# A change to a kernel

A Trainium2 kernel in raw Bass. Each change is traced through the code before it is run; then its result is given, and at the end why.

## The inputs

The reference program's inputs, by name, type and shape:

~~~text
L0_attn_x: float32 [8, 1024, 256]
L0_attn_W_attn: float32 [768, 256]
L0_attn_b_attn: float32 [768]
L0_attn_W_proj: float32 [256, 256]
L0_attn_b_proj: float32 [256]
L0_attn_rel_emb: float32 [32, 16]
L0_ffn_in_proj_w: float32 [768, 256]
L0_ffn_in_proj_b: float32 [768]
L0_ffn_out_proj_w: float32 [256, 256]
L0_ffn_out_proj_b: float32 [256]
L0_ffn_ln1_g: float32 [256]
L0_ffn_ln1_b: float32 [256]
L0_ffn_ln2_g: float32 [256]
L0_ffn_ln2_b: float32 [256]
L0_ffn_wg: float32 [256, 8]
L0_ffn_w1: float32 [8, 256, 1024]
L0_ffn_b1: float32 [8, 1024]
L0_ffn_w2: float32 [8, 1024, 256]
L0_ffn_b2: float32 [8, 256]
~~~

## The kernel

This version passes the check below. Parts that the changes do not touch are left out, as marked.

~~~python
from contextlib import ExitStack
import numpy as np
import concourse.bass as bass
from concourse import mybir
F32 = mybir.dt.float32
BF16 = mybir.dt.bfloat16
I32 = mybir.dt.int32
U32 = mybir.dt.uint32
ALU = mybir.AluOpType
ACT = mybir.ActivationFunctionType
AX = mybir.AxisListType
P = 128
B, T, C = 8, 1024, 256
S = B * T
KB = C // P
TILES = S // P
GT = 4
GW = GT * P
NG = TILES // GT
EPS = 1e-5
FH = 4
FD = C // FH
NE = 8
# ... lines 24 to 27 left out
HG = 4
# ... lines 29 to 39 left out
class Core:
# ... lines 41 to 44 left out
    def keep(self, name, shape, dt=F32):
        return self.ctx.enter_context(self.nc.sbuf_tensor(name, shape, dt))
class Phase(ExitStack):
    def __init__(self, core, name):
        super().__init__()
        self.core, self.name, self.sems = core, name, []
    def sb(self, name, shape, dt=F32):
        return self.enter_context(self.core.nc.sbuf_tensor(f"{self.name}_{name}", shape, dt))
    def sem(self, name):
        sem = self.enter_context(self.core.nc.semaphore(f"{self.name}_{name}"))
        self.sems.append(sem)
        return sem
# ... lines 57 to 59 left out
    def _clear(self):
        for sem in self.sems:
            self.core.nc.gpsimd.sem_clear(sem)
        self.core.nc.all_engine_barrier()
def wait_apart(eng, sem, value):
    eng.wait_ge(sem, value)
    if not isinstance(value, int):
        eng.nop(nofuse=True)
def row_bcast(ap_1d, n):
    return bass.AP(tensor=ap_1d.tensor, offset=ap_1d.offset, ap=[[0, P], [1, n]])
# ... lines 70 to 77 left out
def under(g, k):
    return isinstance(g, int) and g < k
def over(ap, count, at):
    return ap.unsqueeze(at).to_broadcast(list(ap.shape[:at]) + [count] + list(ap.shape[at:]))
def prepare_constants(core, d, relrow, neard, neardT):
    nc = core.nc
    core.ident = core.keep("ident", [P, P])
    core.identb = core.keep("identb", [P, P], BF16)
    core.mask = core.keep("mask", [P, 4 * P], BF16)
    core.before = core.keep("before", [P, P])
    core.ones = core.keep("ones", [P, P])
    core.winT = core.keep("winT", [P, KB, 3 * C])
    core.woutT = core.keep("woutT", [P, KB, C])
    core.wattnT = core.keep("wattnT", [P, KB, 3 * C])
    core.wprojT = core.keep("wprojT", [P, KB, C])
    core.wg = core.keep("wg", [P, KB, NE])
    core.rows = {k: core.keep("row_" + k, [P, C]) for k in
                 ("ffn_v", "ffn_out", "ln1_g", "ln1_b", "ln2_g", "ln2_b", "attn_v", "proj")}
# ... lines 96 to 101 stand in the diff
        wraw = ph.sb("wraw", [P, 16, C])
        hankel = ph.sb("hankel", [P, 2 * AH, 2 * P])
        toeplitz = ph.sb("toeplitz", [P, 2 * AH, 2 * P])
        flip = ph.sb("flip", [P, P])
        embT = ph.sb("embT", [AH, NBUCKET])
# ... lines 107 to 112 left out
        s_w, s_emb, s_rows, s_line, s_near, s_neard, s_flip = (
            ph.sem(x) for x in ("w", "emb", "rows", "line", "near", "neard", "flip"))
        s_pool, s_dve, s_ident, s_tps, s_tsb, s_linesb = (
            ph.sem(x) for x in ("pool", "dve", "ident", "tps", "tsb", "linesb"))
# ... lines 117 to 119 left out
        for m in range(2):
            jobs.append((6 + m, core.woutT, m * P))
# ... lines 122 to 127 left out
        def _(sp):
            for k, (name, at, n) in enumerate((("L0_ffn_in_proj_w", 0, 6), ("L0_ffn_out_proj_w", 6, 2),
                                               ("L0_attn_W_attn", 8, 6), ("L0_attn_W_proj", 14, 2))):
                sp.dma_start(wraw[:, at:at + n, :], d[name].rearrange("(m p) c -> p m c", p=P)).then_inc(s_w, 16)
            sp.dma_start(core.wg[:, :, :], d["L0_ffn_wg"].rearrange("(k p) e -> p k e", p=P)).then_inc(s_rows, 16)
            for dst, src, n in (("ffn_v", d["L0_ffn_in_proj_b"][2 * C:3 * C], C), ("ffn_out", d["L0_ffn_out_proj_b"], C),
                                ("ln1_g", d["L0_ffn_ln1_g"], C), ("ln1_b", d["L0_ffn_ln1_b"], C),
                                ("ln2_g", d["L0_ffn_ln2_g"], C), ("ln2_b", d["L0_ffn_ln2_b"], C),
                                ("attn_v", d["L0_attn_b_attn"][2 * C:3 * C], C), ("proj", d["L0_attn_b_proj"], C)):
                sp.dma_start(core.rows[dst][:, :], row_bcast(src, n)).then_inc(s_rows, 16)
# ... lines 138 to 144 left out
            for way in range(2):
                for h in range(AH):
                    src = bass.AP(tensor=relrow.tensor, offset=(h * 2 + way) * 3 * P, ap=[[1, P], [1, 2 * P]])
# ... lines 148 to 157 left out
        def _(pool):
            nc.gpsimd.memset(core.ident[:, :], 0.0).then_inc(s_pool, 1)
            nc.gpsimd.memset(core.ones[:, :], 1.0).then_inc(s_pool, 1)
# ... lines 161 to 172 left out
        def _(dve):
            n = [0]
            def link(ins):
                n[0] += 1
                ins.then_inc(s_dve, 1)
# ... lines 178 to 231 left out
def prepare_experts(core, d, w12d, b12d):
    nc = core.nc
    FB = FF // P
    with Phase(core, "experts") as ph:
        w12 = ph.sb("w12", [P, KB, NE * C])
        b12 = ph.sb("b12", [P, NE * C])
        s_kept = ph.sem("kept")
# ... lines 239 to 244 left out
        s_w = [ph.sem("w0"), ph.sem("w1")]
        s_b2, s_b1, s_tps, s_tsb, s_w12ps, s_w12sb, s_b1w, s_b12ps, s_b12sb = (
            ph.sem(x) for x in ("b2", "b1", "tps", "tsb", "w12ps", "w12sb", "b1w", "b12ps", "b12sb"))
# ... lines 248 to 268 left out
        def _(pe):
            def body(e, u):
                half = e // 2 if isinstance(e, int) else None
                pe.wait_ge(s_w[u], (e - u) * 16 + 32)
                for q in range(4):
                    if not under(e, 1):
                        pe.wait_ge(s_tsb, e * 4 - 3 + q)
                    for fb in range(2 * q, 2 * q + 2):
                        for k in range(KB):
                            at = (fb % 2 * KB + k) * P
                            mm = nc.tensor.transpose(core.ps[:, q, at:at + P], w1[:, u, k, fb * P:(fb + 1) * P],
                                                     core.ident[:, :])
# ... lines 281 to 297 left out
        def copy_w1T(eng, copy, e, q):
# ... lines 299 to 301 left out
            copy(w1T[:, 2 * q:2 * q + 2, :], core.ps[:, q, :].rearrange("p (f c) -> p f c", f=2)).then_inc(s_tsb, 1)
        @block.scalar
        def _(act):
            def body(e, u):
                act.wait_ge(s_w12ps, e + 1)
                nc.scalar.copy(w12[:, :, bass.ds(e * C, C)],
# ... lines 308 to 310 left out
        def _(dve):
            dve.wait_ge(s_b1, 16 * NE)
            dve.wait_ge(s_b2, 16)
            def body(e, u):
                if not under(e, 1):
                    dve.wait_ge(s_b12ps, e)
                nc.vector.tensor_copy(b1w[:, :, :], b1T[:, bass.ds(e, 1), :].rearrange("p o f -> p (o f)")
                                      .unsqueeze(2).to_broadcast([P, FB, P])).then_inc(s_b1w, 1)
                for q in range(4):
                    copy_w1T(dve, nc.vector.tensor_copy, e, q)
                dve.wait_ge(s_b12ps, e + 1)
# ... lines 322 to 328 stand in the diff
    with Phase(core, name) as ph:
        xin = ph.sb("xin", [P, 2, GT, C])
        xres = ph.sb("xres", [P, 2, GT, C])
        xT = ph.sb("xT", [P, 2, KB, GW])
        qT = ph.sb("qT", [P, 2, 2, GW])
        kT = ph.sb("kT", [P, 2, FH, GW])
        vv = ph.sb("vv", [P, 2, GT, C])
        prob = ph.sb("prob", [P, 2, FH, P])
        probT = ph.sb("probT", [P, FH * P])
# ... lines 338 to 344 stand in the diff
        xst, xmv, xve, xrs = ph.sb("xst", [P, GT, 6]), ph.sb("xmv", [P, GT, 2]), ph.sb("xve", [P, GT]), ph.sb("xrs", [P, GT])
        yst, ymv, yve, yrs = ph.sb("yst", [P, GT, 6]), ph.sb("ymv", [P, GT, 2]), ph.sb("yve", [P, GT]), ph.sb("yrs", [P, GT])
        s_load = [ph.sem("load0"), ph.sem("load1")]
# ... lines 348 to 359 stand in the diff
        @block.sync
        def _(sp):
            def store(n, u):
                sp.wait_ge(s_y1, n + 1)
                sp.dma_start(y1g[:, bass.ds(n * GT * C, GT * C)], y1[:, u, :, :].rearrange(
                    "p t c -> p (t c)")).then_inc(s_store[u], 16)
            def body(n, u):
                if not under(n, 2):
                    sp.wait_ge(s_xres, n - 1)
                    sp.wait_ge(s_xTps, 2 * n - 2)
                sp.dma_start(xin[:, u, :, :].rearrange("p t c -> p (t c)"),
                             xg[:, bass.ds(n * GT * C, GT * C)]).then_inc(s_load[u], 16)
                if not under(n, 3):
                    store(n - 3, 1 - u)
            groups(sp, NG, 4, 0, body)
            for n in range(NG - 3, NG):
                store(n, n % 2)
            for u in range(2):
# ... lines 378 to 400 stand in the diff
                elif j == 2:
                    pe.wait_ge(s_qsb, 2 * n + 2)
                else:
                    pe.wait_ge(s_ksb, 2 * n + 1)
                for k in range(KB):
                    mm = nc.tensor.matmul(bank[QK], core.winT[:, k, j * P:(j + 1) * P], xT[:, u, k, :],
                                          start=(k == 0), stop=(k == KB - 1))
                mm.then_inc(s_qkps, 1)
            def project_v(n, u, h):
                if h == 0:
                    if not under(n, 2):
                        pe.wait_ge(s_res, 2 * (n - 1))
                    elif n == 1:
# ... lines 414 to 419 left out
                for t in (2 * h, 2 * h + 1):
                    for k in range(KB):
                        mm = nc.tensor.matmul(bank[VY][:, (t % 2) * C:(t % 2 + 1) * C], xT[:, u, k, t * P:(t + 1) * P],
                                              core.winT[:, k, 2 * C:3 * C], start=(k == 0), stop=(k == KB - 1))
                mm.then_inc(s_vps, 1)
            def scores(n, u, t):
                if t == 0:
# ... lines 427 to 435 stand in the diff
                                          skip_group_check=True)
                mm.then_inc(s_sps, 1)
            def transpose_p(n, t):
                pe.wait_ge(s_pn, 4 * n + t + 1)
                if not (under(n, 1) and t < 1):
                    pe.wait_ge(s_pTsb, 4 * n + t)
                for h in range(FH):
                    mm = nc.tensor.transpose(bank[PT][:, h * P:(h + 1) * P], prob[:, t % 2, h, :], core.ident[:, :])
                mm.then_inc(s_pTps, 1)
            def weigh_v(n, u, t):
# ... lines 446 to 449 left out
                for h in range(FH):
                    a = h % 2 * FD
                    mm = nc.tensor.matmul(bank[OO][a:a + FD, (h // 2) * P:(h // 2 + 1) * P],
# ... lines 453 to 455 left out
            def project_out(n, h, last):
# ... lines 457 to 459 left out
                elif h == 0:
                    pe.wait_ge(s_res, 2 * n)
                else:
                    pe.wait_ge(s_res, 2 * n + 1)
                for t in (2 * h, 2 * h + 1):
                    for k in range(KB):
# ... lines 466 to 495 stand in the diff
            project_v(0, 0, 1)
            pe.wait_ge(s_kz, 1)
            def body(n, u):
                prev, nxt, nxt2 = exist(n)
                scores(n, u, 0)
# ... lines 501 to 506 stand in the diff
                if nxt:
                    project_qk(n + 1, 1 - u, 1)
# ... lines 509 to 514 stand in the diff
                scores(n, u, 3)
                transpose_p(n, 2)
                if nxt:
                    project_qk(n + 1, 1 - u, 3)
                weigh_v(n, u, 2)
# ... lines 520 to 539 stand in the diff
                act.wait_ge(s_negm, 4 * n + t + 1)
                for h in range(FH):
                    ins = nc.scalar.activation(prob[:, t % 2, h, :], bank[SC[t % 2]][:, h * P:(h + 1) * P], ACT.Exp,
# ... lines 543 to 556 stand in the diff
                    r = slice(a * FD, (a + 1) * FD)
                    ins = nc.scalar.activation(kT[r, u, 2 * (j - 2) + a, :], bank[QK][r, :], ACT.Identity,
                                               bias=core.ffn_qk_b[r, j:j + 1], scale=1.0)
                ins.then_inc(s_ksb, 1)
            def o_out(n, t):
# ... lines 562 to 567 stand in the diff
            k_out(0, 0, 2)
            k_out(0, 0, 3)
            def body(n, u):
# ... lines 571 to 592 stand in the diff
                dve.wait_ge(s_load[u], (n - u) * 8 + 16)
                for t in range(GT):
                    ins = nc.vector.bn_stats(xst[:, t, :], xin[:, u, t, :])
                ins.then_inc(s_xst, 1)
                wait_apart(dve, s_xst, n + 1)
                for t in range(GT):
                    ins = nc.vector.bn_aggr(xmv[:, t, :], xst[:, t, :])
                ins.then_inc(s_xmv, 1)
                dve.wait_ge(s_xmv, n + 1)
                nc.vector.tensor_scalar(xve[:, :], xmv[:, :, 1], EPS, None, ALU.add).then_inc(s_xve, 1)
            def x_norm(n, u):
                dve.wait_ge(s_xrs, n + 1)
                for t in range(GT):
                    ins = nc.vector.tensor_scalar(xin[:, u, t, :], xin[:, u, t, :], xmv[:, t, 0:1], xrs[:, t:t + 1],
                                                  ALU.subtract, ALU.mult)
                ins.then_inc(s_xn, 1)
            def y_stats(n):
                dve.wait_ge(s_res, 2 * n + 2)
                for t in range(GT):
                    ins = nc.vector.bn_stats(yst[:, t, :], res[:, t, :])
                ins.then_inc(s_yst, 1)
                wait_apart(dve, s_yst, n + 1)
                for t in range(GT):
                    ins = nc.vector.bn_aggr(ymv[:, t, :], yst[:, t, :])
                ins.then_inc(s_ymv, 1)
                dve.wait_ge(s_ymv, n + 1)
                nc.vector.tensor_scalar(yve[:, :], ymv[:, :, 1], EPS, None, ALU.add).then_inc(s_yve, 1)
            def y_norm(n, u):
# ... lines 621 to 627 stand in the diff
                ins.then_inc(s_yn, 1)
            def maxima(n, t):
                dve.wait_ge(s_sps, 4 * n + t + 1)
                nc.vector.tensor_reduce(negm[:, t % 2, :], bank[SC[t % 2]].rearrange("p (h c) -> p h c", h=FH),
                                        AX.X, ALU.max, negate=True).then_inc(s_negm, 1)
            def normalise(n, t):
# ... lines 634 to 641 stand in the diff
            def q_out(n, u, j):
                dve.wait_ge(s_qkps, 4 * n + j + 1)
                nc.vector.tensor_scalar(qT[:, u, j, :], bank[QK], core.ffn_qk_b[:, j:j + 1], FD ** -0.5,
                                        ALU.add, ALU.mult).then_inc(s_qsb, 1)
            def v_out(n, u, h):
                dve.wait_ge(s_vps, 2 * n + h + 1)
                nc.vector.tensor_tensor(vv[:, u, 2 * h:2 * h + 2, :], bank[VY].rearrange("p (t c) -> p t c", t=2),
                                        over(core.rows["ffn_v"][:, :], 2, 1), ALU.add).then_inc(s_vsb, 1)
            def y_out(n, u, h):
                dve.wait_ge(s_yps, 2 * n + h + 1)
                dve.wait_ge(s_xres, n + 1)
# ... lines 653 to 662 stand in the diff
            q_out(0, 0, 0)
            q_out(0, 0, 1)
            v_out(0, 0, 0)
            v_out(0, 0, 1)
            def body(n, u):
                prev, nxt, nxt2 = exist(n)
# ... lines 669 to 671 left out
                if prev:
                    y_out(n - 1, 1 - u, 1)
# ... lines 674 to 677 left out
                if prev:
                    y_stats(n - 1)
                if nxt:
                    q_out(n + 1, 1 - u, 1)
                maxima(n, 2)
                pT_out(n, 1)
# ... lines 684 to 689 stand in the diff
                if nxt2:
                    x_stats(n + 2, u)
# ... lines 692 to 702 stand in the diff
            y_out(NG - 1, (NG - 1) % 2, 1)
            y_stats(NG - 1)
            y_norm(NG - 1, (NG - 1) % 2)
            logits_out(NG - 1)
        @block.gpsimd
        def _(pool):
            def x_rstd(n):
                pool.wait_ge(s_xve, n + 1)
# ... lines 711 to 716 stand in the diff
                nc.gpsimd.tensor_tensor(y1[:, u, :, :], y1[:, u, :, :], over(core.rows["ln1_g"][:, :], GT, 1),
                                        ALU.mult).then_inc(s_ymul, 1)
            def y_shift(n, u):
                pool.wait_ge(s_ymul, n + 1)
                nc.gpsimd.tensor_tensor(y1[:, u, :, :], y1[:, u, :, :], over(core.rows["ln1_b"][:, :], GT, 1),
                                        ALU.add).then_inc(s_y1, 1)
            def x_bias(n, u):
# ... lines 724 to 726 left out
                nc.gpsimd.tensor_tensor(xres[:, u, :, :], xin[:, u, :, :], over(core.rows["ffn_out"][:, :], GT, 1),
                                        ALU.add).then_inc(s_xres, 1)
# ... lines 729 to 731 left out
            def body(n, u):
                prev, nxt, nxt2 = exist(n)
                if prev:
# ... lines 735 to 737 left out
                if nxt2:
# ... lines 739 to 745 left out
def route_dispatch(core, name, logits, y1d, x, disp, sent):
    nc = core.nc
    RING = 8
    AT = 2 * C
    srcs = [a.rearrange("(p t) c -> p t c", p=P) for a in (y1d, x)]
    with Phase(core, name) as ph:
        def tile(n, *shape, dt=F32):
            return ph.sb(n, [P, *shape], dt)
        mx, se, first, keep, loc, rank, drop, dscan, t2, t3 = (tile(n, TILES) for n in (
            "mx", "se", "first", "keep", "loc", "rank", "drop", "dscan", "t2", "t3"))
# ... lines 756 to 763 left out
        s_dve, s_iota, s_dif, s_ex, s_rt, s_base, s_drt, s_dbase = (ph.sem(x) for x in (
# ... lines 765 to 767 left out
        gate, number = tile("gate", TILES), tile("number", TILES, dt=I32)
        s_load = [ph.sem(f"load{i}") for i in range(RING)]
        s_sent = core.indirect[0:RING]
        s_number, s_pad, s_cols = ph.sem("number"), ph.sem("pad"), ph.sem("cols")
        bank = [core.ps[:, i, :] for i in range(8)]
# ... lines 773 to 782 left out
        def _(pool):
# ... lines 784 to 787 left out
            for n in range(NG):
                pool.wait_ge(s_cols, n + 1)
# ... lines 790 to 800 left out
        def _(pe):
            pe.wait_ge(s_rt, 1)
            nc.tensor.matmul(bank[0][:, 0:NE], core.before[:, :], rowtot[:, 0:NE], start=True, stop=True)
            nc.tensor.matmul(bank[1][:, 0:NE], core.ones[:, :], rowtot[:, 0:NE], start=True, stop=True).then_inc(s_base, 1)
# ... lines 805 to 807 left out
        def _(dve):
            n = [0]
            def link(ins):
                n[0] += 1
                ins.then_inc(s_dve, 1)
                dve.wait_ge(s_dve, n[0])
            V = nc.vector
            link(V.tensor_reduce(mx[:, :], logits[:, :, :], AX.X, ALU.max))
            V.tensor_tensor(dif[:, :, :], logits[:, :, :], over(mx[:, :], NE, 2), ALU.subtract).then_inc(s_dif, 1)
# ... lines 817 to 867 left out
            for n in range(NG):
                q, rows = n % RING, slice(n * GT, (n + 1) * GT)
# ... lines 870 to 873 left out
                V.tensor_copy(ring[:, q, :, AT + 1].bitcast(I32), number[:, rows]).then_inc(s_cols, 1)
def experts(core, name, disp, w12d, b12d, out, base):
    nc = core.nc
    RING = 8
    AT = 2 * C
    rows = disp.rearrange("(g p t) c -> g p (t c)", p=P, t=GT)
    with Phase(core, name) as ph:
        w12 = ph.sb("w12", [P, KB, NE * C])
        b12 = ph.sb("b12", [P, NE * C])
        s_w = ph.sem("w")
        xs = ph.sb("xs", [P, RING, GT, AT + 8])
        xT = ph.sb("xT", [P, 2, KB, GW])
# ... lines 886 to 889 left out
        s_load = [ph.sem(f"load{r}") for r in range(RING)]
        s_sent = core.indirect[8:8 + RING]
        s_tps, s_tsb, s_zps, s_sum, s_st, s_mv, s_ve, s_sd, s_inv, s_rs, s_norm, s_scaled, s_fin = (ph.sem(x) for x in (
            "tps", "tsb", "zps", "sum", "st", "mv", "ve", "sd", "inv", "rs", "norm", "scaled", "fin"))
        bank = [core.ps[:, i, :] for i in range(8)]
        block = ph.block()
        @block.sync
        def _(sp):
            for n in range(NG):
# ... lines 899 to 901 left out
                sp.dma_start(xs[:, r, :, :].rearrange("p t c -> p (t c)"), rows[n, :, :]).then_inc(s_load[r], 16)
# ... lines 903 to 938 left out
        def _(act):
            def xT_out(n):
                for k in range(KB):
# ... lines 942 to 944 left out
                    nc.scalar.copy(xT[:, n % 2, k, :], bank[2 * (n % 2) + k]).then_inc(s_tsb, 1)
# ... lines 946 to 948 left out
            def normalise(n):
                r = n % RING
                act.wait_ge(s_rs, n + 1)
                for t in range(GT):
                    ins = nc.scalar.activation(res[:, r, t, :], res[:, r, t, :], ACT.Identity,
                                               bias=nb[:, n % 2, t:t + 1], scale=rs[:, n % 2, t:t + 1])
                ins.then_inc(s_norm, 1)
# ... lines 956 to 964 left out
        def _(dve):
            def sums(n):
                r = n % RING
                dve.wait_ge(s_load[r], 16 * (n // RING + 1))
                for h in range(2):
                    dve.wait_ge(s_zps, 2 * n + h + 1)
                    for t in (2 * h, 2 * h + 1):
                        ins = nc.vector.scalar_tensor_tensor(
                            out=res[:, r, t, :], in0=bank[4 + 2 * (n % 2) + h][:, (t % 2) * C:(t % 2 + 1) * C],
                            scalar=xs[:, r, t, AT:AT + 1], in1=xs[:, r, t, 0:C], op0=ALU.mult, op1=ALU.add)
                    ins.then_inc(s_sum, 1)
                dve.wait_ge(s_sum, 2 * n + 2)
                for t in range(GT):
                    ins = nc.vector.bn_stats(st[:, t, :], res[:, r, t, :])
                ins.then_inc(s_st, 1)
                dve.wait_ge(s_st, n + 1)
                for t in range(GT):
                    ins = nc.vector.bn_aggr(mv[:, n % 2, t, :], st[:, t, :])
                ins.then_inc(s_mv, 1)
                dve.wait_ge(s_mv, n + 1)
                nc.vector.tensor_scalar(ve[:, n % 2, :], mv[:, n % 2, :, 1], EPS, None, ALU.add).then_inc(s_ve, 1)
            def factors(n):
# ... lines 987 to 991 left out
                nc.vector.scalar_tensor_tensor(out=nb[:, n % 2, :], in0=mv[:, n % 2, :, 0], scalar=-1.0,
                                               in1=rs[:, n % 2, :], op0=ALU.mult, op1=ALU.mult).then_inc(s_rs, 1)
            def scale(n):
                r = n % RING
                dve.wait_ge(s_norm, n + 1)
                nc.vector.tensor_tensor(res[:, r, :, :], res[:, r, :, :], over(core.rows["ln2_g"][:, :], GT, 1),
                                        ALU.mult).then_inc(s_scaled, 1)
                dve.wait_ge(s_scaled, n + 1)
                nc.vector.tensor_tensor(res[:, r, :, :], res[:, r, :, :], xs[:, r, :, C:2 * C], ALU.add).then_inc(s_fin, 1)
# ... lines 1001 to 1019 left out
def attention_qkv(core, x, qd, kd, vall):
    nc = core.nc
    rows = x.rearrange("(g t p) c -> g p t c", p=P, t=GT)
    with Phase(core, "qkv") as ph:
        xin = ph.sb("xin", [P, 2, GT, C])
        xT = ph.sb("xT", [P, 2, KB, GW])
# ... lines 1026 to 1028 left out
        s_load = [ph.sem("load0"), ph.sem("load1")]
        s_store = [ph.sem(f"store{j}") for j in range(4)]
        (s_xst, s_xmv, s_xve, s_xrs, s_xn, s_tps, s_tsb0, s_tsb1, s_qkps, s_f, s_hi, s_r, s_mid, s_lo, s_vps, s_vsb) = (
            ph.sem(x) for x in ("xst", "xmv", "xve", "xrs", "xn", "tps", "tsb0", "tsb1", "qkps", "f", "hi", "r",
                                "mid", "lo", "vps", "vsb"))
        bank = [core.ps[:, i, :] for i in range(8)]
        QK, V = (2, 3, 6, 7), (4, 5)
# ... lines 1036 to 1093 left out
        def _(act):
            def xT_out(n, u):
                act.wait_ge(s_tps, 2 * n + 1)
                nc.scalar.copy(xT[:, u, 0, :], bank[0]).then_inc(s_tsb0, 1)
            def high(n, j):
# ... lines 1099 to 1101 left out
                nc.scalar.copy(part[:, j, 0, :], f[:, j, :]).then_inc(s_hi, 1)
            def middle(n, j):
                act.wait_ge(s_r, 4 * n + j + 1)
                nc.scalar.copy(part[:, j, 1, :], f[:, j, :]).then_inc(s_mid, 1)
# ... lines 1106 to 1119 left out
        def _(dve):
            def x_stats(n, u):
                dve.wait_ge(s_load[u], (n - u) * 8 + 16)
                for t in range(GT):
                    ins = nc.vector.bn_stats(xst[:, t, :], xin[:, u, t, :])
                ins.then_inc(s_xst, 1)
                wait_apart(dve, s_xst, n + 1)
                for t in range(GT):
                    ins = nc.vector.bn_aggr(xmv[:, t, :], xst[:, t, :])
                ins.then_inc(s_xmv, 1)
                dve.wait_ge(s_xmv, n + 1)
                nc.vector.tensor_scalar(xve[:, :], xmv[:, :, 1], EPS, None, ALU.add).then_inc(s_xve, 1)
            def x_norm(n, u):
                dve.wait_ge(s_xrs, n + 1)
                for t in range(GT):
                    ins = nc.vector.tensor_scalar(xin[:, u, t, :], xin[:, u, t, :], xmv[:, t, 0:1], xrs[:, t:t + 1],
# ... lines 1136 to 1161 left out
            def body(n, u):
                nxt, nxt2 = exist(n)
# ... lines 1164 to 1220 left out
def attention_core(core, qd, kd, neard, neardT, lowd, vall):
    nc = core.nc
    NU = B * NHG
    HALF = QB // 2
    HW = HALF * P
# ... lines 1226 to 1255 left out
    with Phase(core, "attn") as ph:
        qst = ph.sb("qst", [KROWS, 3, 2, HG, HW], BF16)
        kst = ph.sb("kst", [KROWS, 3, HG, T], BF16)
        bias = ph.sb("bias", [P, HG, T])
# ... lines 1260 to 1262 left out
        oT = ph.sb("oT", [P, HW])
# ... lines 1264 to 1267 left out
        rinv = ph.sb("rinv", [P, 2, HALF, HG])
        s_load = [ph.sem(f"load{i}") for i in range(3)]
        s_bT = [ph.sem(f"bT{i}") for i in range(3)]
        s_near = [ph.sem(f"near{hh}") for hh in range(HG)]
        s_part = [ph.sem("part0"), ph.sem("part1")]
        s_lowd = [ph.sem("lowd0"), ph.sem("lowd1")]
        s_row = [ph.sem("row0"), ph.sem("row1")]
        s_fin = [ph.sem("fin0"), ph.sem("fin1")]
        (s_vz, s_one, s_vb, s_bz, s_lz, s_S, s_low, s_lowT, s_chain, s_ST, s_exp, s_PV, s_Osb, s_Y, s_rinv,
         s_marked, s_seed) = (
            ph.sem(x) for x in ("vz", "one", "vb", "bz", "lz", "S", "low", "lowT", "chain", "ST", "exp", "PV", "Osb",
# ... lines 1279 to 1291 left out
        def _(sp):
# ... lines 1293 to 1314 left out
            def rows(n, u, half):
# ... lines 1316 to 1341 left out
        def _(pe):
# ... lines 1343 to 1354 left out
            def tile(n, u, t):
# ... lines 1356 to 1360 left out
                if near:
                    pe.wait_ge(s_seed, SEEDED[NT] * n + SEEDED[t + 1])
                elif not (under(n, 1) and t < 2):
                    pe.wait_ge(s_exp, NT * n + t - 1)
                at = 0
                for k, (hh, j, qb, nb) in enumerate(pieces):
                    x = (qb - half * HALF) * P
                    mm = nc.tensor.matmul(tbank[t % 2][:, at:at + nb * P], kst[:, u, hh, j * P:(j + 1) * P],
                                          qst[:, u, half, hh, x:x + nb * P], start=(k == 0 and not near), stop=False,
                                          skip_group_check=True)
                    at += nb * P
                mm.then_inc(s_ST, 1)
            def weigh_v(n, u, g):
                pe.wait_ge(s_exp, NT * n + FIRST[g + 1])
# ... lines 1375 to 1399 left out
            for i in range(2):
                nc.tensor.matmul(tbank[i], core.identb[:, :], core.mask[:, :], start=True, stop=True).then_inc(s_marked, 1)
# ... lines 1402 to 1422 left out
        def _(act):
            def seed(n, u, t):
                pieces = TILE[t][4]
                if t == 0:
                    act.wait_ge(s_bT[u], (n - u) * 64 // 3 + 64 if isinstance(n, int) else (n - u) // 3 * 64 + 64)
                if not (under(n, 1) and t < 2):
                    act.wait_ge(s_exp, NT * n + t - 1)
                near = biasT[:, u, pieces[0][0], :]
                if all(near_block(*p[1:3]) for p in pieces):
                    nc.scalar.copy(tbank[t % 2].rearrange("p (a c) -> p a c", a=2), over(near[:, 0:2 * P], 2, 1)
                                   ).then_inc(s_seed, 1)
                else:
                    nc.scalar.copy(tbank[t % 2][:, 3 * P:4 * P], bias[:, 0, 0:P])
                    nc.scalar.copy(tbank[t % 2][:, 0:3 * P], near).then_inc(s_seed, 1)
            def exps(n, u, t):
# ... lines 1438 to 1442 left out
                nc.scalar.activation(probT[:, g % 2, i, 0:w], tbank[t % 2][:, 0:w], ACT.Exp, scale=-1.0
                                     ).then_inc(s_exp, 1)
# ... lines 1445 to 1449 left out
            def copy_o(n, half):
# ... lines 1451 to 1453 left out
                nc.scalar.copy(oT[:, :], obank[half]).then_inc(s_Osb, 1)
# ... lines 1455 to 1468 left out
        def _(dve):
# ... lines 1470 to 1486 left out
            def finish(n, half):
                dve.wait_ge(s_Y, 2 * n + half + 1)
                turned = obank[half].rearrange("p (i h d) -> p i h d", i=HALF, h=HG)
                nc.vector.reciprocal(rinv[:, half, :, :], turned[:, :, :, AD]).then_inc(s_rinv, 1)
                dve.wait_ge(s_rinv, 2 * n + half + 1)
                nc.vector.tensor_tensor(
# ... lines 1493 to 1495 left out
                    over(rinv[:, half, :, :].rearrange("p i h -> p (i h)"), AD, 2), ALU.mult).then_inc(s_fin[half], 1)
            nc.vector.memset(bias[:, :, 0:T - 2 * P], 0.0).then_inc(s_bz, 1)
# ... lines 1498 to 1555 left out
def attention_out(core, x, vall, out):
    nc = core.nc
    rows, outs = (a.rearrange("(g t p) c -> g p t c", p=P, t=GT) for a in (x, out))
    with Phase(core, "proj") as ph:
# ... lines 1560 to 1562 left out
        s_load = [ph.sem("load0"), ph.sem("load1")]
        s_store = [ph.sem("store0"), ph.sem("store1")]
        s_y, s_xb, s_tps, s_tsb0, s_tsb1, s_ops, s_osb = (ph.sem(x) for x in (
            "y", "xb", "tps", "tsb0", "tsb1", "ops", "osb"))
        bank = [core.ps[:, i, :] for i in range(8)]
# ... lines 1568 to 1586 left out
        def _(pe):
# ... lines 1588 to 1598 left out
            def body(n, u):
                if not (isinstance(n, int) and n == NG - 1):
# ... lines 1601 to 1614 left out
        def _(act):
            def yT_out(n, u):
                act.wait_ge(s_tps, 2 * n + 1)
                nc.scalar.copy(yT[:, u, 0, :], bank[2 * u]).then_inc(s_tsb0, 1)
            yT_out(0, 0)
            def body(n, u):
                if not (isinstance(n, int) and n == NG - 1):
                    yT_out(n + 1, 1 - u)
                act.wait_ge(s_osb, 2 * n + 2)
                act.dma_start(outs[bass.ds(n, 1), :, :, :].rearrange("o p t c -> p (o t) c"),
# ... lines 1625 to 1629 left out
        def _(dve):
            def yT_out(n, u):
                dve.wait_ge(s_tps, 2 * n + 2)
                nc.vector.tensor_copy(yT[:, u, 1, :], bank[2 * u + 1]).then_inc(s_tsb1, 1)
            yT_out(0, 0)
            def body(n, u):
                if not (isinstance(n, int) and n == NG - 1):
                    yT_out(n + 1, 1 - u)
                dve.wait_ge(s_load[u], (n - u) * 8 + 16)
                nc.vector.tensor_tensor(xr[:, u, :, :], xr[:, u, :, :], over(core.rows["proj"][:, :], GT, 1),
                                        ALU.add).then_inc(s_xb, 1)
                dve.wait_ge(s_xb, n + 1)
                for h in range(2):
                    dve.wait_ge(s_ops, 2 * n + h + 1)
                    nc.vector.tensor_tensor(xr[:, u, 2 * h:2 * h + 2, :],
                                            bank[4 + h].rearrange("p (t c) -> p t c", t=2),
                                            xr[:, u, 2 * h:2 * h + 2, :], ALU.add).then_inc(s_osb, 1)
            groups(dve, NG, 2, 2, body)
# ... lines 1648 to 1654 stand in the diff
    def scratch(name, shape, dt=F32):
        return nc.dram_tensor(name, shape, dt, kind="Internal").ap()
    x = d["L0_attn_x"].rearrange("b t c -> (b t) c")
    y = out.rearrange("b t c -> (b t) c")
    x1, x2, y1d = (scratch(n, (S, C)) for n in ("x1", "x2", "y1d"))
# ... lines 1660 to 1666 left out
    with ExitStack() as ctx:
        core = Core(nc, ctx)
        prepare_constants(core, d, relrow, neard, neardT)
        prepare_experts(core, d, w12d, b12d)
        ffn(core, "ffn1", x, y1d, disp, w12d, b12d, x1, 0)
# ... lines 1672 to 1676 left out
        ffn(core, "ffn2", x2, y1d, disp, w12d, b12d, y, 1)
# ... lines 1678 to 1698 left out
~~~

## The check

Each version is built for the chip and then run in the instruction-level simulator with its race detector on. The run must end, and the outputs must be finite and agree with the reference within bounds. A version can fail by a data race, a semaphore race, a deadlock, NaN or inf, wrong values, a read of memory that it has not written, or a refusal by the build. The simulator fills memory that was never written with NaN and refuses most reads of bytes that still belong to an earlier tile.

## Change 1, to the kernel above

~~~diff
--- before.py
+++ after.py
@@ -96,6 +96,9 @@
     core.ffn_qk_b = core.keep("ffn_qk_b", [P, 4])
     core.attn_qk_b = core.keep("attn_qk_b", [P, 4])
     core.mhalf = core.keep("mhalf", [P, GT])
+    core.gatew = core.keep("gatew", [P, 2 * KB, 32])
+    core.gate_in, core.gate_row = core.keep("gate_in", [P, 1]), core.keep("gate_row", [P, NE])
+    core.fourth = core.keep("fourth", [P, NE])
     starts = bucket_starts()
     order = [(b, s) for b, s in enumerate(starts) if s is not None]
     with Phase(core, "const") as ph:
@@ -322,7 +325,7 @@
                 nc.vector.tensor_tensor(b12[:, bass.ds(e * C, C)], core.ps[:, 5, 0:C], b2r[:, bass.ds(e * C, C)],
                                         ALU.add).then_inc(s_b12sb, 1)
             groups(dve, NE, 2, 0, body)
-def ffn_attention(core, name, x, y1d, logits):
+def ffn_attention(core, name, x, y1d, logits, first):
     nc = core.nc
     xg = x.rearrange("(p t) c -> p (t c)", p=P)
     y1g = y1d.rearrange("(p t) c -> p (t c)", p=P)
@@ -338,7 +341,10 @@
         oT = ph.sb("oT", [P, KB, GW])
         res = ph.sb("res", [P, GT, C])
         y1 = ph.sb("y1", [P, 2, GT, C])
-        y1T = ph.sb("y1T", [P, KB, GW])
+        lgT = ph.sb("lgT", [P, GW])
+        wback = ph.sb("wback", [P, KB, C])
+        cols = ph.sb("cols", [P, 6])
+        gh = ph.sb("gh", [P, KB, 2 * NE])
         negm = ph.sb("negm", [P, 2, FH])
         rsum = ph.sb("rsum", [P, 2, FH])
         rinv = ph.sb("rinv", [P, 2, FH])
@@ -348,12 +354,14 @@
         s_store = [ph.sem("store0"), ph.sem("store1")]
         (s_xst, s_xmv, s_xve, s_xrs, s_xn, s_xres, s_xTps, s_xTsb, s_qkps, s_qsb, s_ksb, s_vps, s_vsb,
          s_sps, s_negm, s_exp, s_rinv, s_pn, s_pTps, s_pTsb, s_ops, s_osb, s_yps, s_res, s_yst, s_ymv, s_yve, s_yrs,
-         s_yn, s_ymul, s_y1, s_yTps, s_yTsb, s_lgps, s_lgsb, s_kz) = (ph.sem(x) for x in (
+         s_yn, s_ymul, s_y1, s_gx, s_lgps, s_lgT, s_lgtr, s_lgsb, s_kz, s_seed) = (ph.sem(x) for x in (
             "xst", "xmv", "xve", "xrs", "xn", "xres", "xTps", "xTsb", "qkps", "qsb", "ksb", "vps", "vsb",
             "sps", "negm", "exp", "rinv", "pn", "pTps", "pTsb", "ops", "osb", "yps", "res", "yst", "ymv", "yve", "yrs",
-            "yn", "ymul", "y1", "yTps", "yTsb", "lgps", "lgsb", "kz"))
+            "yn", "ymul", "y1", "gx", "lgps", "lgT", "lgtr", "lgsb", "kz", "seed"))
+        s_back, s_wback, s_cols, s_gh, s_sums, s_zeros, s_centred, s_gps, s_gate = (ph.sem(x) for x in (
+            "back", "wback", "cols", "gh", "sums", "zeros", "centred", "gps", "gate"))
         bank = [core.ps[:, i, :] for i in range(8)]
-        TR, QK, VY, SC, PT, OO = (0, 1), 2, 3, (4, 5), 6, 7
+        TR, LG, QK, VY, SC, PT, OO = 0, 1, 2, 3, (4, 5), 6, 7
         def exist(n):
             return not under(n, 1), not isinstance(n, int) or n < NG - 1, not isinstance(n, int) or n < NG - 2
         block = ph.block()
@@ -378,23 +386,43 @@
                 sp.wait_ge(s_store[u], 16 * (NG // 2))
         @block.tensor
         def _(pe):
-            def transpose_x(n, u):
+            def gate_weights():
+                for i, row in enumerate(("ln1_g", "ln1_b", "ffn_out")):
+                    for k in range(KB):
+                        nc.tensor.matmul(bank[OO][:, 2 * i + k:2 * i + k + 1], core.rows[row][:, k * P:(k + 1) * P],
+                                         core.ident[:, 0:1], start=True, stop=True)
+                for k in range(KB):
+                    for j in range(KB):
+                        mm = nc.tensor.transpose(bank[PT][:, (2 * k + j) * P:(2 * k + j + 1) * P],
+                                                 core.woutT[:, j, k * P:(k + 1) * P], core.ident[:, :])
+                mm.then_inc(s_back, 1)
+                pe.wait_ge(s_gh, 4)
+                for k in range(KB):
+                    mm = nc.tensor.matmul(bank[LG][:, 0:2 * NE], core.ones[:, :], gh[:, k, :], start=(k == 0),
+                                          stop=(k == KB - 1))
+                mm.then_inc(s_sums, 1)
+                pe.wait_ge(s_wback, 1)
+                pe.wait_ge(s_centred, 1)
+                for j in range(KB):
+                    for k in range(KB):
+                        nc.tensor.matmul(bank[QK][:, j * NE:(j + 1) * NE], wback[:, k, j * P:(j + 1) * P],
+                                         core.gatew[:, k, 0:NE], start=(k == 0), stop=(k == KB - 1))
+                for k in range(KB):
+                    mm = nc.tensor.matmul(bank[VY][0:32, 0:1], core.gatew[:, k, :], cols[:, 4 + k:5 + k],
+                                          start=(k == 0), stop=(k == KB - 1))
+                mm.then_inc(s_gps, 1)
+            def transpose_x(n, u, k):
                 pe.wait_ge(s_xn, n + 1)
-                if not under(n, 3):
-                    pe.wait_ge(s_yTsb, 2 * (n - 2))
-                elif n:
-                    pe.wait_ge(s_xTsb, 2 * n)
-                for k in range(KB):
-                    for t in range(GT):
-                        mm = nc.tensor.transpose(bank[TR[k]][:, t * P:(t + 1) * P], xin[:, u, t, k * P:(k + 1) * P],
-                                                 core.ident[:, :])
-                    mm.then_inc(s_xTps, 1)
+                if not under(n, 1) or k:
+                    pe.wait_ge(s_xTsb, 2 * n + k)
+                for t in range(GT):
+                    mm = nc.tensor.transpose(bank[TR][:, t * P:(t + 1) * P], xin[:, u, t, k * P:(k + 1) * P],
+                                             core.ident[:, :])
+                mm.then_inc(s_xTps, 1)
             def project_qk(n, u, j):
                 if j == 0:
                     pe.wait_ge(s_xTsb, 2 * n + 2)
-                    if not under(n, 3):
-                        pe.wait_ge(s_lgsb, n - 2)
-                    elif n:
+                    if not under(n, 1):
                         pe.wait_ge(s_ksb, 2 * n)
                 elif j == 1:
                     pe.wait_ge(s_qsb, 2 * n + 1)
@@ -427,9 +455,7 @@
                     pe.wait_ge(s_qsb, 2 * n + 2)
                     pe.wait_ge(s_ksb, 2 * n + 2)
                 if not (under(n, 1) and t < 2):
-                    pe.wait_ge(s_exp, 4 * n + t - 1)
-                nc.tensor.matmul(bank[SC[t % 2]], core.identb[:, :], core.mask[:, :], start=True, stop=False,
-                                 skip_group_check=True)
+                    pe.wait_ge(s_seed, 4 * n + t - 1)
                 for h in range(FH):
                     mm = nc.tensor.matmul(bank[SC[t % 2]][:, h * P:(h + 1) * P], qT[:, u, h // 2, t * P:(t + 1) * P],
                                           kT[:, u, h, t * P:(t + 1) * P], start=False, stop=(h == FH - 1),
@@ -466,30 +492,33 @@
                         mm = nc.tensor.matmul(bank[VY][:, (t % 2) * C:(t % 2 + 1) * C], oT[:, k, t * P:(t + 1) * P],
                                               core.woutT[:, k, :], start=(k == 0), stop=(k == KB - 1))
                 mm.then_inc(s_yps, 1)
-            def transpose_y(n, u):
-                pe.wait_ge(s_y1, n + 1)
-                if isinstance(n, int) and n >= NG - 2:
-                    pe.wait_ge(s_yTsb, 2 * n)
-                else:
-                    pe.wait_ge(s_xTsb, 2 * (n + 3))
+            def gate_x(n, u):
+                if not under(n, 1):
+                    pe.wait_ge(s_lgsb, n)
                 for k in range(KB):
-                    for t in range(GT):
-                        mm = nc.tensor.transpose(bank[TR[k]][:, t * P:(t + 1) * P],
-                                                 y1[:, u, t, k * P:(k + 1) * P], core.ident[:, :])
-                    mm.then_inc(s_yTps, 1)
-            def gate_logits(n):
-                pe.wait_ge(s_yTsb, 2 * n + 2)
-                if isinstance(n, int) and n >= NG - 2:
-                    pe.wait_ge(s_lgsb, n)
-                else:
-                    pe.wait_ge(s_ksb, 2 * (n + 3))
+                    mm = nc.tensor.matmul(bank[LG][32 * k:32 * k + 32, :], core.gatew[:, k, :], xT[:, u, k, :],
+                                          start=True, stop=True)
+                mm.then_inc(s_gx, 1)
+            def gate_o(n):
+                for k in range(KB):
+                    mm = nc.tensor.matmul(bank[LG][64 + 32 * k:96 + 32 * k, :], core.gatew[:, KB + k, :], oT[:, k, :],
+                                          start=True, stop=True)
+                mm.then_inc(s_lgps, 1)
+            def gate_back(n):
+                pe.wait_ge(s_lgT, n + 1)
                 for t in range(GT):
-                    for k in range(KB):
-                        mm = nc.tensor.matmul(bank[QK][:, t * NE:(t + 1) * NE], y1T[:, k, t * P:(t + 1) * P],
-                                              core.wg[:, k, :], start=(k == 0), stop=(k == KB - 1))
-                mm.then_inc(s_lgps, 1)
-            transpose_x(0, 0)
-            transpose_x(1, 1)
+                    mm = nc.tensor.matmul(bank[LG][:, t * NE:(t + 1) * NE], lgT[:, t * P:(t + 1) * P], core.fourth[:, :],
+                                          start=True, stop=True)
+                mm.then_inc(s_lgtr, 1)
+            for i in range(2):
+                nc.tensor.matmul(bank[SC[i]], core.identb[:, :], core.mask[:, :], start=True, stop=True)
+            if first:
+                gate_weights()
+            for n in range(2):
+                for k in range(KB):
+                    transpose_x(n, n, k)
+            if first:
+                pe.wait_ge(s_gate, 1)
             for j in range(4):
                 project_qk(0, 0, j)
             project_v(0, 0, 0)
@@ -501,6 +530,7 @@
                 scores(n, u, 1)
                 if prev:
                     project_out(n - 1, 1, False)
+                    gate_o(n - 1)
                 if nxt:
                     project_qk(n + 1, 1 - u, 0)
                 transpose_p(n, 0)
@@ -509,6 +539,8 @@
                 weigh_v(n, u, 0)
                 scores(n, u, 2)
                 transpose_p(n, 1)
+                if prev:
+                    gate_back(n - 1)
                 if nxt:
                     project_qk(n + 1, 1 - u, 2)
                 weigh_v(n, u, 1)
@@ -520,20 +552,19 @@
                 if nxt:
                     project_v(n + 1, 1 - u, 0)
                 transpose_p(n, 3)
-                if prev:
-                    transpose_y(n - 1, 1 - u)
                 weigh_v(n, u, 3)
+                if nxt2:
+                    transpose_x(n + 2, u, 0)
+                gate_x(n, u)
                 project_out(n, 0, not nxt)
-                if prev:
-                    gate_logits(n - 1)
                 if nxt:
                     project_v(n + 1, 1 - u, 1)
                 if nxt2:
-                    transpose_x(n + 2, u)
+                    transpose_x(n + 2, u, 1)
             groups(pe, NG, 2, 2, body)
             project_out(NG - 1, 1, True)
-            transpose_y(NG - 1, (NG - 1) % 2)
-            gate_logits(NG - 1)
+            gate_o(NG - 1)
+            gate_back(NG - 1)
         @block.scalar
         def _(act):
             def exps(n, t):
@@ -543,14 +574,20 @@
                                                bias=negm[:, t % 2, h:h + 1], scale=1.0,
                                                accum_out=rsum[:, t % 2, h:h + 1])
                 ins.then_inc(s_exp, 1)
+            def seed(n, t):
+                act.wait_ge(s_exp, 4 * n + t - 1)
+                nc.scalar.copy(bank[SC[t % 2]], core.mask[:, :]).then_inc(s_seed, 1)
             def xT_out(n, u):
+                if not under(n, 2):
+                    act.wait_ge(s_gx, n - 1)
                 for k in range(KB):
                     act.wait_ge(s_xTps, 2 * n + k + 1)
-                    nc.scalar.copy(xT[:, u, k, :], bank[TR[k]]).then_inc(s_xTsb, 1)
-            def yT_out(n):
-                for k in range(KB):
-                    act.wait_ge(s_yTps, 2 * n + k + 1)
-                    nc.scalar.copy(y1T[:, k, :], bank[TR[k]]).then_inc(s_yTsb, 1)
+                    nc.scalar.copy(xT[:, u, k, :], bank[TR]).then_inc(s_xTsb, 1)
+            def lgT_out(n):
+                act.wait_ge(s_lgps, n + 1)
+                if not under(n, 1):
+                    act.wait_ge(s_lgtr, n)
+                nc.scalar.activation(lgT[:, :], bank[LG], ACT.Identity, bias=core.gate_in[:, :], scale=1.0).then_inc(s_lgT, 1)
             def k_out(n, u, j):
                 act.wait_ge(s_qkps, 4 * n + j + 1)
                 for a in range(2):
@@ -562,6 +599,10 @@
                 act.wait_ge(s_ops, 4 * n + t + 1)
                 nc.scalar.copy(oT[:, :, t * P:(t + 1) * P], bank[OO][:, 0:KB * P].rearrange(
                     "p (k c) -> p k c", k=KB)).then_inc(s_osb, 1)
+            if first:
+                act.wait_ge(s_back, 1)
+                nc.scalar.copy(wback[:, :, :].rearrange("p k c -> p (k c)"), bank[PT]).then_inc(s_wback, 1)
+                act.wait_ge(s_gate, 1)
             act.wait_ge(s_kz, 1)
             xT_out(0, 0)
             xT_out(1, 1)
@@ -571,22 +612,26 @@
                 prev, nxt, nxt2 = exist(n)
                 exps(n, 0)
                 exps(n, 1)
+                seed(n, 2)
+                if prev:
+                    lgT_out(n - 1)
                 o_out(n, 0)
+                seed(n, 3)
                 exps(n, 2)
                 if nxt:
                     k_out(n + 1, 1 - u, 2)
+                    seed(n + 1, 0)
                 o_out(n, 1)
                 exps(n, 3)
                 if nxt:
                     k_out(n + 1, 1 - u, 3)
+                    seed(n + 1, 1)
                 o_out(n, 2)
-                if prev:
-                    yT_out(n - 1)
                 o_out(n, 3)
                 if nxt2:
                     xT_out(n + 2, u)
             groups(act, NG, 2, 2, body)
-            yT_out(NG - 1)
+            lgT_out(NG - 1)
         @block.vector
         def _(dve):
             def x_stats(n, u):
@@ -621,7 +666,6 @@
                 dve.wait_ge(s_yrs, n + 1)
                 if not under(n, 2):
                     dve.wait_ge(s_store[u], (n - u) * 8)
-                    dve.wait_ge(s_yTps, 2 * (n - 1))
                 for t in range(GT):
                     ins = nc.vector.tensor_scalar(y1[:, u, t, :], res[:, t, :], ymv[:, t, 0:1], yrs[:, t:t + 1],
                                                   ALU.subtract, ALU.mult)
@@ -634,8 +678,10 @@
                 dve.wait_ge(s_exp, 4 * n + t + 1)
                 nc.vector.reciprocal(rinv[:, t % 2, :], rsum[:, t % 2, :]).then_inc(s_rinv, 1)
                 dve.wait_ge(s_rinv, 4 * n + t + 1)
-                nc.vector.tensor_tensor(prob[:, t % 2, :, :], prob[:, t % 2, :, :], over(rinv[:, t % 2, :], P, 2),
-                                        ALU.mult).then_inc(s_pn, 1)
+                for h in range(FH):
+                    ins = nc.vector.tensor_scalar(prob[:, t % 2, h, :], prob[:, t % 2, h, :], rinv[:, t % 2, h:h + 1], None,
+                                                  ALU.mult)
+                ins.then_inc(s_pn, 1)
             def pT_out(n, t):
                 dve.wait_ge(s_pTps, 4 * n + t + 1)
                 nc.vector.tensor_copy(probT[:, :], bank[PT]).then_inc(s_pTsb, 1)
@@ -653,10 +699,39 @@
                 nc.vector.tensor_tensor(res[:, 2 * h:2 * h + 2, :], bank[VY].rearrange("p (t c) -> p t c", t=2),
                                         xres[:, u, 2 * h:2 * h + 2, :], ALU.add).then_inc(s_res, 1)
             def logits_out(n):
-                dve.wait_ge(s_lgps, n + 1)
-                nc.vector.tensor_copy(logits[:, bass.ds(n * GT, GT), :], bank[QK][:, 0:GT * NE].rearrange(
-                    "p (t e) -> p t e", t=GT)).then_inc(s_lgsb, 1)
+                dve.wait_ge(s_lgtr, n + 1)
+                dve.wait_ge(s_yrs, n + 1)
+                for t in range(GT):
+                    ins = nc.vector.scalar_tensor_tensor(
+                        out=logits[:, bass.ds(n * GT + t, 1), :].rearrange("p t e -> p (t e)"),
+                        in0=bank[LG][:, t * NE:(t + 1) * NE], scalar=yrs[:, t:t + 1], in1=core.gate_row[:, :],
+                        op0=ALU.mult, op1=ALU.add)
+                ins.then_inc(s_lgsb, 1)
+            def gate_weights():
+                nc.vector.memset(core.gatew[:, :, :], 0.0).then_inc(s_zeros, 1)
+                nc.vector.memset(core.gate_in[:, :], 0.0).then_inc(s_zeros, 1)
+                nc.vector.tensor_reduce(core.fourth[:, :], core.ident[:, :].rearrange("p (g c) -> p c g", g=4)[:, 0:NE, :],
+                                        AX.X, ALU.add).then_inc(s_zeros, 1)
+                dve.wait_ge(s_back, 1)
+                nc.vector.tensor_copy(cols[:, :], bank[OO][:, 0:6]).then_inc(s_cols, 1)
+                dve.wait_ge(s_cols, 1)
+                for i in range(2):
+                    for k in range(KB):
+                        nc.vector.tensor_scalar(gh[:, k, i * NE:(i + 1) * NE], core.wg[:, k, :], cols[:, 2 * i + k:2 * i + k + 1],
+                                                None, ALU.mult).then_inc(s_gh, 1)
+                dve.wait_ge(s_gh, 4)
+                dve.wait_ge(s_zeros, 3)
+                dve.wait_ge(s_sums, 1)
+                for k in range(KB):
+                    ins = nc.vector.scalar_tensor_tensor(out=core.gatew[:, k, 0:NE], in0=bank[LG][:, 0:NE], scalar=-1.0 / C,
+                                                         in1=gh[:, k, 0:NE], op0=ALU.mult, op1=ALU.add)
+                nc.vector.tensor_copy(core.gate_row[:, :], bank[LG][:, NE:2 * NE]).then_inc(s_centred, 1)
+                dve.wait_ge(s_gps, 1)
+                nc.vector.tensor_copy(core.gatew[:, KB:2 * KB, 0:NE], bank[QK][:, 0:KB * NE].rearrange("p (k e) -> p k e", k=KB))
+                nc.vector.tensor_copy(core.gate_in[0:32, :], bank[VY][0:32, 0:1]).then_inc(s_gate, 1)
             nc.vector.memset(kT[:, :, :, :], 0.0).then_inc(s_kz, 1)
+            if first:
+                gate_weights()
             for n in range(2):
                 x_stats(n, n)
                 x_norm(n, n)
@@ -684,6 +759,8 @@
                 if prev:
                     y_norm(n - 1, 1 - u)
                 normalise(n, 2)
+                if prev:
+                    logits_out(n - 1)
                 maxima(n, 3)
                 pT_out(n, 2)
                 normalise(n, 3)
@@ -692,11 +769,9 @@
                 if nxt:
                     v_out(n + 1, 1 - u, 0)
                 pT_out(n, 3)
-                y_out(n, u, 0)
                 if nxt2:
                     x_norm(n + 2, u)
-                if prev:
-                    logits_out(n - 1)
+                y_out(n, u, 0)
                 if nxt:
                     v_out(n + 1, 1 - u, 1)
             groups(dve, NG, 2, 2, body)
@@ -711,6 +786,8 @@
                 nc.gpsimd.tensor_tensor(xrs[:, :], xve[:, :], core.mhalf[:, :], ALU.pow).then_inc(s_xrs, 1)
             def y_rstd(n):
                 pool.wait_ge(s_yve, n + 1)
+                if not under(n, 1):
+                    pool.wait_ge(s_lgsb, n)
                 nc.gpsimd.tensor_tensor(yrs[:, :], yve[:, :], core.mhalf[:, :], ALU.pow).then_inc(s_yrs, 1)
             def y_scale(n, u):
                 pool.wait_ge(s_yn, n + 1)
@@ -1648,7 +1725,7 @@
 def ffn(core, name, x, y1d, disp, w12d, b12d, out, turn):
     with Phase(core, name) as ph:
         logits = ph.sb("logits", [P, TILES, NE])
-        ffn_attention(core, name + "_a", x, y1d, logits)
+        ffn_attention(core, name + "_a", x, y1d, logits, turn == 0)
         route_dispatch(core, name + "_r", logits, y1d, x, disp, turn * 16 * TILES // 8)
         experts(core, name + "_e", disp, w12d, b12d, out, turn * 16 * TILES // 8)
 def macaron(nc, d, out):
~~~

### Trace

1. Diff in order.
- Constants: `gatew` [P,4,32], `gate_in` [P,1], `gate_row` and `fourth` [P,8], about 580 bytes per partition.
- Buffers: `y1T` (4096 B) goes; `lgT` 2048 B, `wback` 2048 B, `cols` 24 B and `gh` 128 B come. Growth is small.
- Semaphores: `s_yTps`, `s_yTsb` go; `s_gx`, `s_lgT`, `s_lgtr`, `s_seed` and nine setup ones come. Banks: TR=0, LG=1.
- PE: `gate_weights`, per-k `transpose_x`, unmasked `scores`, `gate_x`, `gate_o`, `gate_back`.
- Act: `seed`, `lgT_out`, a gx wait in `xT_out`. DVE: new `logits_out`, `gate_weights`, a per-head `normalise`, `x_norm` ahead of `y_out`. Pool: an lgsb wait in `y_rstd`.

2. Mask seeding. Does `start=False` add onto the ScalarE copy? The Trainium skill's PSUM page states that engine writes leave has_written alone and that a matmul without first_mm adds where the bit is set. The two primer matmuls (identb × mask, `start=True`, 512 columns, 128 partitions) set every bit of banks 4 and 5 and deposit the mask for tiles (0,0) and (0,1). Nothing in this phase later uses `start=True` there: gate_weights uses banks 7, 6, 1, 2, 3. The bits stay set, in both ffn calls.

3. Seed counts. Act order is seed(0,2)=1, seed(0,3)=2, seed(1,0)=3, seed(1,1)=4. PE waits `4 * n + t - 1`: 1, 2, 3, 4. For n=7: 29, 30 for t=2,3 and 27, 28 for t=0,1; matching. Seed(n,t) waits `s_exp` 4n+t-1, the exp of tile t-2, which itself waited on `s_negm`, so both readers of the bank are finished. The last group makes no seed for n+1, and nobody waits for one.

4. Can seeds deadlock? scores(n,2) needs exps(n,0) and exps(n,1), whose scores precede it on PE. seed(n,3) follows o_out(n,0), fed by weigh_v(n,0), issued before scores(n,3). seed(n+1,0) follows k_out(n+1,2), fed by project_qk(n+1,2) in the same body. No cycle there.

5. TR as a single bank. transpose (n,k) is number 2n+k and waits `s_xTsb, 2 * n + k`, every earlier copy. Startup: (0,0) free, (0,1) needs 1, (1,0) needs 2, (1,1) needs 3; Act supplies them from xT_out(0,0) and xT_out(1,1). In the body, (n+2,1) needs 2n+5, from xT_out(n+2) k=0, which waits `s_gx` n+1: gate_x(n) stands before it on PE. Only k=0 precedes gate_x(n), so no cycle.

6. Is xT overwritten while gate_x reads it? xT_out(n+2) waits for n+1 gx increments, and gate_x(n) is number n+1. The projections reading group n ran earlier on PE, where matmuls complete in program order.

7. Moved y_out. transpose_x(n+2,0) now precedes project_out(n,0) on PE and needs `s_xn`; DVE now runs x_norm(n+2) before y_out(n,0), which needs that projection. The order fits. Bank VY still alternates v(n+1,0), y(n,0), v(n+1,1), y(n,1) on both engines. The wait lines at 457 to 459 are left out and unchanged.

8. Bank LG cycle. gate_x(n) waits `s_lgsb, n`, meaning logits_out(n-1) has read it. gate_o(n) follows in the next body; lgT_out(n) waits `s_lgps` n+1, and gate_x(n) is earlier on the same PE queue. gate_back(n) waits `s_lgT` n+1; logits_out(n) waits `s_lgtr` n+1. lgT reuse: lgT_out(n) waits `s_lgtr, n`. The four 32-partition outputs at 0, 32, 64, 96 fill all 128 partitions × 512 columns, so the activation reads no unwritten word. The TensorE page allows column starts 0/32/64/96 with outputs of 32 partitions.

9. Does oT stay valid for gate_o(n-1)? It follows project_out(n-1,1), which reads the second half of the same oT. The next overwriter, o_out(n,0), waits for weigh_v(n,0), later on PE.

10. Removed waits. project_qk j=0 lost the gate waits because QK no longer holds logits; `s_ksb, 2 * n` covers the last k_out reader. y_norm lost `s_yTps`: y1 is now read afterwards only by Pool and the store, and `s_store[u]` remains. `yrs` gains a reader, logits_out(n-1), and y_rstd(n) waits `s_lgsb, n`. y_rstd(n-1) in body n needs logits_out(n-2) from the prior DVE body.

11. Setup handshake. PE posts `s_back`; DVE copies OO, builds gh (4); PE makes sums; DVE centres; PE waits `s_wback` and `s_centred`, then posts `s_gps`; DVE posts `s_gate`. Act copies PT on `s_back`. Each wait looks backwards, with no cycle. PE touches only TR until `s_gate`, so DVE's reads of QK and VY collide with nothing. `s_zeros` 3 orders the memsets before the partial writes; Act waits `s_gate` before using `gate_in`.

12. Is gate_row ordered before its DVE reader? `s_centred` goes to PE, PE posts `s_gps`, and DVE waits it. Yes. In ffn2 the constants persist in core, behind the phase end.

13. Algebra. OO columns 2i+k hold gain, shift and output bias for channel kP+p, matching wg's layout. gatew = g·wg minus its column mean over C=256, which removes the row mean. wback[:,k,jP+c] = Wout[kP+p, jP+c], as column (2k+j)P says, so QK gives WoutᵀG per input channel. gate_in is bias·G in partitions 0 to 7, added once. `fourth` has ones at 32g+e, e, summing the quadrants. yrs × sum + b·wg equals LN(res)·wg, since res is normalised x plus bias plus projection. The memset leaves columns 8 to 31 zero, so no NaN enters the contraction.

14. New operands. logits_out has one PSUM tensor input and SBUF others; the gate centring likewise. normalise's pointer column `rinv[:, t % 2, h:h + 1]` follows the `s_rinv` wait. Rounding of logits differs slightly in fp32; a routing near-tie could flip, but nothing printed points to one.

15. Tail. project_out, gate_o(15), lgT_out(15) at `s_lgps` 16, gate_back at `s_lgT` 16, logits_out at `s_lgtr` 16. The counts meet.

16. No fault was found. The riskiest new access is the accumulation onto ScalarE-seeded banks; the primer matmuls with `start=True` close it for the bits and `pe.wait_ge(s_seed, 4 * n + t - 1)` for the order. Residual risk lies in unseen lines and in near-tied routing. The forecast is that the version passes.

Verdict before the run: it passes the check (chance of passing: 86 in 100).

### Result

The version passed the check.

## Why change 1 passed

A near version deadlocked:

~~~text
DeadlockException: Deadlock detected!
simulate(): machine quiescent with 10 timeline(s) still parked — deadlock:
  Core 0: DVE waits for PE, PE waits for DVE.
  The program has branches, so an instruction said to be still to come may never run.
  Core 0: DVE is stuck at I-2333 (EventSemaphore, just before kernel.py:699): ffn1_a_yps (Sem167) is 0 and must be >= 1. PE I-1132 (Matmult, kernel.py:492) would add 1, but comes 16 instructions after I-1113, where PE is stuck; 11 more instructions would add to it.
[cut]
~~~

From that version to this one:

~~~diff
--- before.py
+++ after.py
@@ -553,7 +553,7 @@
                     project_v(n + 1, 1 - u, 0)
                 transpose_p(n, 3)
+                weigh_v(n, u, 3)
                 if nxt2:
                     transpose_x(n + 2, u, 0)
-                weigh_v(n, u, 3)
                 gate_x(n, u)
                 project_out(n, 0, not nxt)
@@ -770,7 +770,7 @@
                     v_out(n + 1, 1 - u, 0)
                 pT_out(n, 3)
-                y_out(n, u, 0)
                 if nxt2:
                     x_norm(n + 2, u)
+                y_out(n, u, 0)
                 if nxt:
                     v_out(n + 1, 1 - u, 1)
~~~

The place most easily broken is the pair of queues at the end of the loop body. PE issues `transpose_x(n + 2, u, 0)` before `project_out(n, 0, not nxt)`, and the transpose starts with `pe.wait_ge(s_xn, n + 1)`, called with n + 2. That increment comes from `x_norm(n + 2, u)` on DVE. `y_out(n, u, 0)` waits `s_yps`, which `project_out` raises.

With `y_out` first on DVE, as in the near version, each queue waits for something behind the other's wait. The message shows it at group 0: DVE is stuck with `ffn1_a_yps` at 0, needing 1. The adding Matmult, I-1132, stands 16 instructions behind I-1113, where PE is stuck. The cut message does not name PE's semaphore; likely it is `s_xn`, needing 3 while only groups 0 and 1 are normalised.

This version places `x_norm(n + 2, u)` before `y_out(n, u, 0)`. What stands ahead of it on DVE, `v_out(n + 1, 1 - u, 0)` and `pT_out(n, 3)`, needs only PE work issued before the transpose, so the cycle is gone. The rule comes from the code and the message: an in-order queue must not wait for an increment whose producer sits behind a wait on that queue's own later work.

The trace in hindsight. Step 7 decided it: it pairs the early transpose with "DVE now runs x_norm(n+2) before y_out(n,0)", the order the near version lacked. Step 16 ranks seeding as the riskiest access, while the near run broke on queue order; step 7 had already closed that. Step 4 does not mention `lgT_out(n - 1)` between the two seeds; it needs `gate_o(n - 1)`, which PE issues before `scores(n, u, 2)`, so it holds. Step 7 leaves the unprinted start of `project_out` open and says so. The pass settles step 14's doubt about near-tied routing for the test's inputs only. For the simulator it also agrees with step 2 on accumulation over the seeded banks; on the chip that was not run.

To carry over. When a change moves a matmul or transpose earlier on PE, check that its DVE producer is issued ahead of every DVE wait that needs PE work placed after it.
